# A change to a kernel

A Trainium2 kernel in Tile for eight cores. Each change is traced through the code before it is run; then its result is given, and at the end why.

## The inputs

From the reference program:

~~~python
kernel_name = 'mk_vit_tower_d1_tok_img768_r4_74b49c'
~~~

The reference program's inputs, by name, type and shape, before any split over the cores:

~~~text
x: bfloat16 [64, 3, 224, 224]
L0_tok_w_proj: bfloat16 [768, 192]
L0_tok_b_proj: bfloat16 [192]
L0_tok_ln_gamma: bfloat16 [192]
L0_tok_ln_beta: bfloat16 [192]
L0_attn_w_qkv: bfloat16 [192, 576]
L0_attn_w_proj: bfloat16 [192, 192]
L0_attn_b_proj: bfloat16 [192]
L0_ffn_w1: bfloat16 [12, 192]
L0_ffn_w2: bfloat16 [3072, 12]
L0_ffn_w_mfc: bfloat16 [3072, 192]
L0_ffn_w_proj: bfloat16 [192, 3072]
~~~

## The kernel

This version passes the check below.

~~~python
import concourse.bass as bass
from concourse import mybir
from concourse.kernels.custom_comms.operand import get_peer_info
from concourse.libnrt import PhysicalAddress, logical_to_physical_core_id
F32 = mybir.dt.float32
BF = mybir.dt.bfloat16
HF = mybir.dt.float16
I16 = mybir.dt.int16
U32 = mybir.dt.uint32
A = mybir.AluOpType
AF = mybir.ActivationFunctionType
AX = mybir.AxisListType
PSUM = bass.MemoryType.PSUM
NG = 2
NB = 4
TT = 7
GT = TT * 128
E = 192
NF = 24
NJ = 6
EPS = 1e-5
NTOK = 196.0
KTOP = 768.0
ITERS = 5
TH = 7
TD = 4
def input_shard_spec():
    return {"x": (("core_a", "core_b", "hbm"), None, None, None)}
def kernel(tc, ins, outs):
    nc = tc.nc
    out = outs[0]
    x = ins["x"]
    V, S, G, P = nc.vector, nc.scalar, nc.gpsimd, nc.tensor
    with (
        tc.sbuf_pool(name="const", bufs=1) as cp,
        tc.sbuf_pool(name="grp", bufs=2) as gp,
        tc.sbuf_pool(name="wrk", bufs=3) as wp,
        tc.psum_pool(name="acc", bufs=2) as pa,
        tc.psum_pool(name="rot", bufs=4) as ps,
        tc.psum_pool(name="sel", bufs=1) as pk,
        tc.tile_pool(name="dram", bufs=1, space=bass.MemoryType.DRAM) as dp,
    ):
        cnt = [0]
        def small(dt=F32):
            cnt[0] += 1
            return ps.tile([128, 512 if dt == F32 else 1024], dt, tag="rot", name=f"sm{cnt[0]}")
        def side(dt=F32):
            cnt[0] += 1
            return pa.tile([128, 512 if dt == F32 else 1024], dt, tag="acc", name=f"sd{cnt[0]}")
        def tiny(dt=F32, g=0):
            cnt[0] += 1
            return pk.tile([128, 512 if dt == F32 else 1024], dt, tag=f"sel{g}", name=f"tn{cnt[0]}")
        table = dp.tile([3072, 2 * E], BF, name="table")
        XR = cp.tile([128, 3 * 10752], BF, name="XR")
        X = XR[0:112, 0:10752].rearrange("p (c f) -> p c f", c=3)
        Xp = XR[0:112, 10752:21504].rearrange("p (c w f) -> p c w f", c=3, w=14)
        pT = XR[:, 21504:32256].rearrange("p (k t b j) -> p k t b j", k=6, t=TT, b=8)
        wpj = [XR[:, i * 3072:(i + 1) * 3072].rearrange("p (n t) -> p t n", t=NF) for i in range(2)]
        mT = XR[:, 21504:27648].rearrange("p (t k n) -> p t k n", t=NF, k=2)
        wm = XR[:, 27648:32256].rearrange("p (t e) -> p t e", t=NF)
        wtok = cp.tile([128, 6, E], BF, name="wtok")
        gam = cp.tile([128, E], BF, name="gam")
        bet = cp.tile([128, E], BF, name="bet")
        btok = cp.tile([128, E], BF, name="btok")
        bprj = cp.tile([128, E], BF, name="bprj")
        wqkv = cp.tile([128, 2, 576], BF, name="wqkv")
        wpA = cp.tile([128, E], BF, name="wpA")
        wpB = cp.tile([128, E], BF, name="wpB")
        w1n = cp.tile([12, E], BF, name="w1n")
        w2n = cp.tile([128, 288], BF, name="w2n")
        ids = []
        for dt, nm_ in ((BF, "idb"), (HF, "idh"), (F32, "idf")):
            t = cp.tile([128, 128], dt, name=nm_)
            G.memset(t[:], 0.0)
            G.affine_select(out=t[:], in_=t[:], compare_op=A.not_equal, fill=1.0, base=0,
                            pattern=[[-1, 128]], channel_multiplier=1)
            ids.append(t)
        idb, idh, idf = ids
        epst = cp.tile([128, 1], F32, name="epst")
        V.memset(epst[:], EPS)
        scr = cp.tile([128, 1], F32, name="scr")
        S.activation(out=scr[:], in_=epst[:], func=AF.Sqrt)
        for c in range(3):
            for hf in range(2):
                eng = nc.scalar if hf else nc.sync
                eng.dma_start(out=X[hf * 56:(hf + 1) * 56, c, :],
                              in_=x[hf * 4:hf * 4 + 4, c, :, :].rearrange("b (p y) w -> b p (y w)", y=16))
        warm = cp.tile([128, 512], BF, name="warm")
        V.memset(warm[:], 0.0)
        wps = pa.tile([128, 512], F32, tag="acc", name="wps")
        for i in range(15):
            P.matmul(wps[:], lhsT=warm[:, 0:128], rhs=warm[:], start=True, stop=True)
        G.memset(btok[:], 0.0)
        G.memset(bprj[:], 0.0)
        G.memset(wqkv[0:64, 1, :], 0.0)
        nc.scalar.dma_start(out=wtok[:], in_=ins["L0_tok_w_proj"][:].rearrange("(k p) e -> p k e", p=128))
        nc.sync.dma_start(out=btok[0:1, :], in_=ins["L0_tok_b_proj"][:].unsqueeze(0))
        nc.sync.dma_start(out=gam[:], in_=ins["L0_tok_ln_gamma"][:].partition_broadcast(128))
        nc.sync.dma_start(out=bet[:], in_=ins["L0_tok_ln_beta"][:].partition_broadcast(128))
        nc.sync.dma_start(out=wqkv[:, 0, :], in_=ins["L0_attn_w_qkv"][0:128, :])
        nc.sync.dma_start(out=wqkv[64:128, 1, :], in_=ins["L0_attn_w_qkv"][128:192, :])
        nc.sync.dma_start(out=wpA[:], in_=ins["L0_attn_w_proj"][0:128, :])
        for hh in range(2):
            nc.sync.dma_start(out=wpB[hh * 64:(hh + 1) * 64, :], in_=ins["L0_attn_w_proj"][128:192, :])
        nc.sync.dma_start(out=bprj[0:1, :], in_=ins["L0_attn_b_proj"][:].unsqueeze(0))
        nc.sync.dma_start(out=w1n[:], in_=ins["L0_ffn_w1"][:, :])
        nc.sync.dma_start(out=w2n[:], in_=ins["L0_ffn_w2"][:].rearrange("(n t) j -> n (t j)", t=NF))
        nc.sync.dma_start(out=table[:, 0:E], in_=ins["L0_ffn_w_mfc"][:, :])
        G.memset(pT[:, :, :, :, 28:32].rearrange("p k t b j -> p (k t b) j"), 0.0)
        ones = cp.tile([128, 128], BF, name="ones")
        G.memset(ones[:], 0.0)
        G.memset(ones[0:1, :], 1.0)
        ohf = cp.tile([128, NB], F32, name="ohf")
        G.memset(ohf[:], 1.0)
        G.affine_select(out=ohf[:], in_=ohf[:], compare_op=A.is_ge, fill=0.0, base=0,
                        pattern=[[-32, NB]], channel_multiplier=1)
        G.affine_select(out=ohf[:], in_=ohf[:], compare_op=A.is_ge, fill=0.0, base=27,
                        pattern=[[32, NB]], channel_multiplier=-1)
        oh = cp.tile([128, NB], HF, name="oh")
        V.tensor_copy(oh[:], ohf[:])
        xTs, yAs, yBs, sxs, pls = [], [], [], [], []
        for g in range(NG):
            t = cp.tile([128, 2, GT], HF, name=f"xT{g}")
            G.memset(t[0:64, 1, :], 0.0)
            xTs.append(t)
            t = cp.tile([128, GT], BF, name=f"yA{g}")
            G.memset(t[:], 0.0)
            yAs.append(t)
            t = cp.tile([128, GT], BF, name=f"yB{g}")
            G.memset(t[:], 0.0)
            yBs.append(t)
            t = cp.tile([128, 2, NB], HF, name=f"sx{g}")
            G.memset(t[:], 0.0)
            sxs.append(t)
            t = cp.tile([128, 2, NB], F32, name=f"pl{g}")
            G.memset(t[:], 0.0)
            pls.append(t)
        wmts = []
        for i in range(4):
            t = cp.tile([128, 4, 128], BF, name=f"wmt{i}")
            wmts.append(t)
        w1T = cp.tile([128, 2, 8, 12], F32, name="w1T")
        G.memset(w1T[:], 0.0)
        w2b = cp.tile([96, 3, 128], F32, name="w2b")
        wpT = cp.tile([128, NF, E], BF, name="wpT")
        def prep_small():
            t = tiny(BF)
            P.transpose(out=t[:, 0:12], in_=w1n[:, 0:128], identity=idb[0:12, 0:12])
            P.transpose(out=t[:, 12:24], in_=w1n[:, 64:192], identity=idb[0:12, 0:12])
            V.tensor_copy(w1T[:, 0, :, :], t[:, 0:12].unsqueeze(1).broadcast_to([128, 8, 12]))
            V.tensor_copy(w1T[64:128, 1, :, :], t[64:128, 12:24].unsqueeze(1).broadcast_to([64, 8, 12]))
            t = tiny(BF)
            for q in range(3):
                P.transpose(out=t[0:96, q * 128:(q + 1) * 128], in_=w2n[:, q * 96:(q + 1) * 96], identity=idb[:])
            S.copy(w2b[:], t[0:96, 0:384].rearrange("p (q n) -> p q n", q=3))
        def prep_wp():
            for i in range(6):
                t = side(BF)
                for u in range(4):
                    for k in range(2):
                        P.transpose(out=t[:, u * E + k * 64:u * E + k * 64 + 128], in_=wpj[k][:, 4 * i + u, :],
                                    identity=idb[:])
                S.copy(wpT[:, 4 * i:4 * i + 4, :], t[:, 0:768].rearrange("p (t e) -> p t e", t=4))
                if i % 3 == 2:
                    a, b = 4 * i - 8, 4 * i + 4
                    nc.sync.dma_start(out=table[:, E:2 * E].rearrange("(n t) e -> n t e", t=NF)[:, a:b, :],
                                      in_=wpT[:, a:b, :])
                yield
        def prep_mT():
            for i in range(6):
                t = side(BF)
                for u in range(4):
                    for k in range(2):
                        P.transpose(out=t[:, (2 * u + k) * 128:(2 * u + k + 1) * 128],
                                    in_=wm[:, 4 * i + u, k * 64:k * 64 + 128], identity=idb[:])
                eng = V.tensor_copy if i % 2 else S.copy
                eng(mT[:, 4 * i:4 * i + 4, :, :].rearrange("p t k n -> p (t k n)"), t[:])
                yield
        def rstd_of(mv, n, tag):
            sd = wp.tile([128, n], F32, tag=tag + "sd", name=tag + "sd")
            S.activation(out=sd[:], in_=mv[:, :, 1], func=AF.Sqrt, bias=epst[:])
            rs = wp.tile([128, n], F32, tag=tag + "rs", name=tag + "rs")
            V.reciprocal(rs[:], sd[:])
            nm = wp.tile([128, n], F32, tag=tag + "nm", name=tag + "nm")
            V.scalar_tensor_tensor(out=nm[:], in0=mv[:, :, 0], scalar=-1.0, in1=rs[:], op0=A.mult, op1=A.mult)
            return rs, nm
        def stats(src, mv, k):
            st = wp.tile([128, 6], F32, tag="bst", name="bst")
            V.bn_stats(out=st[:], in_=src)
            V.bn_aggr(out=mv[:, k, :], in_=st[:])
        def patches():
            for c in range(3):
                V.tensor_copy(Xp[:, c, :, :].rearrange("p w (y x) -> p w y x", x=16),
                              X[:, c, :].rearrange("p (y w x) -> p w y x", y=16, w=14))
                for h in range(2):
                    k = c * 2 + h
                    for w in range(2):
                        t = small(BF)
                        for t7 in range(TT):
                            P.transpose(out=t[:, t7 * 112:(t7 + 1) * 112],
                                        in_=Xp[:, c, w * 7 + t7, h * 128:(h + 1) * 128], identity=idb[0:112, 0:112])
                        eng = V.tensor_copy if (2 * k + w) % 3 == 0 else S.copy
                        eng(pT[:, k, :, :, w:28:2],
                            t[:, 0:784].rearrange("p (t b j) -> p t b j", t=TT, b=8))
                        wps = side()
                        P.matmul(wps[0:112, :], lhsT=idb[0:112, 0:112], rhs=X[:, c, 0:512], start=True, stop=True)
                        yield
        def tok(g, h, alloc):
            for u in range(4):
                tl = [t for t in (2 * u, 2 * u + 1) if t < TT]
                n = len(tl)
                z = alloc()
                for i, t in enumerate(tl):
                    zo = z[:, i * E:(i + 1) * E]
                    for k in range(6):
                        P.matmul(zo, lhsT=pT[:, k, t, 4 * g:4 * g + 4, :].rearrange("p b j -> p (b j)"),
                                 rhs=wtok[:, k, :], start=(k == 0), stop=False)
                    P.matmul(zo, lhsT=ones[:], rhs=btok[:], start=False, stop=True)
                mv = wp.tile([128, n, 2], F32, tag=f"mvz{n}", name="mvz")
                for i in range(n):
                    stats(z[:, i * E:(i + 1) * E], mv, i)
                rs, nm = rstd_of(mv, n, f"z{n}")
                hu = h[:, 2 * u:2 * u + n, :]
                for i in range(n):
                    S.activation(out=h[:, 2 * u + i, :], in_=z[:, i * E:(i + 1) * E], func=AF.Identity,
                                 scale=rs[:, i:i + 1], bias=nm[:, i:i + 1])
                eng = G if g else V
                eng.tensor_tensor(out=hu, in0=hu, in1=gam[:].unsqueeze(1).broadcast_to([128, n, E]), op=A.mult)
                eng.tensor_tensor(out=hu, in0=hu, in1=bet[:].unsqueeze(1).broadcast_to([128, n, E]), op=A.add)
                yield
        def norm_T(g, src, xn, xT, alloc):
            for t0, n in ((0, 4), (4, 3)):
                mv = wp.tile([128, n, 2], F32, tag=f"mvn{n}", name="mvn")
                for i in range(n):
                    stats(src[:, t0 + i, :], mv, i)
                rs, nm = rstd_of(mv, n, f"n{n}")
                tp = alloc(HF)
                for i in range(n):
                    if i % 2:
                        S.activation(out=xn[:, t0 + i, :], in_=src[:, t0 + i, :], func=AF.Identity,
                                     scale=rs[:, i:i + 1], bias=nm[:, i:i + 1])
                    else:
                        V.tensor_scalar(out=xn[:, t0 + i, :], in0=src[:, t0 + i, :], scalar1=rs[:, i:i + 1],
                                        scalar2=nm[:, i:i + 1], op0=A.mult, op1=A.add)
                    P.transpose(out=tp[:, i * 128:(i + 1) * 128], in_=xn[:, t0 + i, 0:128], identity=idh[:])
                    P.transpose(out=tp[:, 512 + i * 128:512 + (i + 1) * 128], in_=xn[:, t0 + i, 64:192],
                                identity=idh[:])
                c0, c1 = t0 * 128, (t0 + n) * 128
                S.copy(xT[:, 0, c0:c1], tp[:, 0:n * 128])
                (S.copy if g else V.tensor_copy)(xT[64:128, 1, c0:c1], tp[64:128, 512:512 + n * 128])
                yield
        def toks(xT, kb, b0, nb):
            return xT[:, kb, :].rearrange("p (t b j) -> p t b j", t=TT, b=NB)[:, :, b0:b0 + nb, 0:28]
        def sums(xn, dst, sc, alloc):
            sp = alloc()
            for b, (c0, c1) in enumerate(((0, 128), (64, 192))):
                for t in range(TT):
                    P.matmul(sp[0:c1 - c0, b * NB:(b + 1) * NB], lhsT=xn[:, t, c0:c1], rhs=oh[:],
                             start=(t == 0), stop=(t == TT - 1))
            V.tensor_scalar(out=dst[:, 0, :], in0=sp[:, 0:NB], scalar1=sc, scalar2=None, op0=A.mult)
            V.tensor_scalar(out=dst[64:128, 1, :], in0=sp[64:128, NB:2 * NB], scalar1=sc, scalar2=None, op0=A.mult)
        def attn(g, h, h2, xn, xT):
            def asums():
                sx = sxs[g]
                sums(xn, sx, 1.0, small)
                sqk = small()
                for qk in range(2):
                    for kb in range(2):
                        P.matmul(sqk[:, qk * 6:qk * 6 + 4], lhsT=wqkv[:, kb, qk * E:qk * E + 128], rhs=sx[:, kb, :],
                                 start=(kb == 0), stop=(kb == 1))
                for qk in range(2):
                    for pr in range(2):
                        for kb in range(2):
                            P.matmul(sqk[pr * 64:(pr + 1) * 64, qk * 6 + 4:qk * 6 + 6],
                                     lhsT=wqkv[:, kb, qk * E + 128:(qk + 1) * E], rhs=sx[:, kb, 2 * pr:2 * pr + 2],
                                     start=(kb == 0), stop=(kb == 1))
                ssum = wp.tile([128, 2, 6], F32, tag="ssum", name="ssum")
                V.tensor_copy(ssum[:], sqk[:, 0:12].rearrange("p (a i) -> p a i", a=2))
                ssp = wp.tile([128, 6], F32, tag="ssp", name="ssp")
                V.tensor_tensor(out=ssp[:], in0=ssum[:, 0, :], in1=ssum[:, 1, :], op=A.mult)
                return ssp
            def im(ap, i):
                return ap.rearrange("p (t b j) -> p t b j", t=TT, b=2)[:, :, i, :]
            def mm(pr):
                cnt[0] += 1
                qkv = [small() for _ in range(3)]
                for m in (1, 0, 2):
                    for kb in range(2):
                        if pr < 2:
                            P.matmul(qkv[m][:, 0:392], lhsT=wqkv[:, kb, m * E:m * E + 128], rhs=toks(xT, kb, 2 * pr, 2),
                                     start=(kb == 0), stop=(kb == 1))
                        else:
                            for p2 in range(2):
                                P.matmul(qkv[m][p2 * 64:(p2 + 1) * 64, 0:392], lhsT=wqkv[:, kb, m * E + 128:(m + 1) * E],
                                         rhs=toks(xT, kb, 2 * p2, 2), start=(kb == 0), stop=(kb == 1))
                return [t[:, 0:392] for t in qkv]
            def ew1(pr, q, k, v):
                base = 2 * pr
                k2 = wp.tile([128, 392], BF, tag="k2", name="k2")
                jk = wp.tile([128, 392], BF, tag="jk", name="jk")
                for i in range(2):
                    S.activation(out=im(k2[:], i), in_=im(k, i), func=AF.Square,
                                 accum_out=ssq[:, 1, base + i:base + i + 1])
                for i in range(2):
                    S.activation(out=im(jk[:], i), in_=im(q, i), func=AF.Square,
                                 accum_out=ssq[:, 0, base + i:base + i + 1])
                y1 = wp.tile([128, 392], BF, tag="y1", name="y1")
                V.tensor_tensor(out=y1[:], in0=q, in1=k2[:], op=A.mult)
                return y1
            def ew2(pr, v, y1):
                base = 2 * pr
                sl = slice(base, base + 2)
                pp = wp.tile([128, 2, 2], F32, tag="pp", name="pp")
                S.activation(out=pp[:], in_=ssq[:, :, sl], func=AF.Sqrt)
                t1 = wp.tile([128, 2], F32, tag="t1", name="t1")
                V.scalar_tensor_tensor(out=t1[:], in0=pp[:, 0, :], scalar=NTOK, in1=pp[:, 1, :], op0=A.mult, op1=A.mult)
                V.tensor_tensor(out=t1[:], in0=t1[:], in1=ssp[:, sl], op=A.add)
                V.tensor_tensor(out=t1[:], in0=t1[:], in1=pp[:, 1, :], op=A.mult)
                sc = wp.tile([128, 2], F32, tag="sc", name="sc")
                V.reciprocal(sc[:], t1[:])
                vs = wp.tile([128, 392], BF, tag="vs", name="vs")
                for i in range(2):
                    S.activation(out=im(vs[:], i), in_=im(v, i), func=AF.Copy, scale=sc[:, i:i + 1])
                v4 = vs[:].rearrange("p (t b j) -> p t b j", t=TT, b=2)
                y4 = y1[:].rearrange("p (t b j) -> p t b j", t=TT, b=2)
                for p2 in range(2):
                    if pr < 2 and p2:
                        continue
                    r = slice(0, 128) if pr < 2 else slice(p2 * 64, (p2 + 1) * 64)
                    b0 = 2 * pr if pr < 2 else 2 * p2
                    dst = (yA if pr < 2 else yB)[r, :].rearrange("p (t b j) -> p t b j", t=TT, b=NB)
                    V.tensor_tensor(out=dst[:, :, b0:b0 + 2, 0:28], in0=v4[r], in1=y4[r], op=A.mult)
            yA, yB = yAs[g], yBs[g]
            ssq = wp.tile([128, 2, 6], F32, tag="ssq", name="ssq")
            a0 = mm(0)
            yield
            y0 = ew1(0, *a0)
            yield
            a1 = mm(1)
            yield
            ssp = asums()
            yield
            y1_ = ew1(1, *a1)
            yield
            ew2(0, a0[2], y0)
            yield
            a2 = mm(2)
            yield
            ew2(1, a1[2], y1_)
            yield
            y2_ = ew1(2, *a2)
            yield
            ew2(2, a2[2], y2_)
            yield
            for u in range(4):
                tl = [t for t in (2 * u, 2 * u + 1) if t < TT]
                n = len(tl)
                z = small()
                for i, t in enumerate(tl):
                    zo = z[:, i * E:(i + 1) * E]
                    P.matmul(zo, lhsT=yA[:, t * 128:(t + 1) * 128], rhs=wpA[:], start=True, stop=False)
                    P.matmul(zo, lhsT=yB[:, t * 128:(t + 1) * 128], rhs=wpB[:], start=False, stop=False)
                    if u % 2:
                        P.matmul(zo, lhsT=idh[:], rhs=h[:, t, :], start=False, stop=False)
                    P.matmul(zo, lhsT=ones[:], rhs=bprj[:], start=False, stop=True)
                zv = z[:, 0:n * E].rearrange("p (t e) -> p t e", t=n)
                if u % 2:
                    S.copy(h2[:, 2 * u:2 * u + n, :], zv)
                else:
                    V.tensor_tensor(out=h2[:, 2 * u:2 * u + n, :], in0=zv, in1=h[:, 2 * u:2 * u + n, :], op=A.add)
                yield
        def topk(g, xn, idxl, NI, mkf):
            pl = pls[g]
            sums(xn, pl, 1.0 / NTOK, lambda: tiny(g=g))
            yield
            rp = tiny(g=g)
            for b in range(2):
                P.matmul(rp[0:96, 0:NB], lhsT=w1T[:, b, :, :].rearrange("p c j -> p (c j)"), rhs=pl[:, b, :],
                         start=(b == 0), stop=(b == 1))
            rl = wp.tile([96, 8, NB], F32, tag=f"rl{g}", name="rl", bufs=2)
            V.scalar_tensor_tensor(out=rl[:], in0=rp[0:96, 0:NB].unsqueeze(1).broadcast_to([96, 8, NB]), scalar=0.0,
                                   in1=kmask[:], op0=A.max, op1=A.mult)
            yield
            cps = tiny(g=g)
            for q in range(3):
                P.matmul(cps[q * 32:(q + 1) * 32, 0:128], lhsT=rl[:].rearrange("p c b -> p (c b)"), rhs=w2b[:, q, :],
                         start=True, stop=True)
            s12 = wp.tile([96, 2], F32, tag=f"s12{g}", name="s12", bufs=2)
            jka = wp.tile([96, 128], BF, tag=f"jka{g}", name="jka", bufs=2)
            S.activation(out=jka[:], in_=cps[0:96, 0:128], func=AF.Copy, accum_out=s12[:, 0:1])
            S.activation(out=jka[:], in_=cps[0:96, 0:128], func=AF.Square, accum_out=s12[:, 1:2])
            ck = wp.tile([96, 128], F32, tag=f"ck{g}", name="ck", bufs=2)
            V.tensor_tensor(out=ck[:], in0=cps[0:96, 0:128], in1=tbi[:], op=A.add)
            yield
            mo = tiny(g=g)
            P.matmul(mo[0:96, 0:2], lhsT=bonesf[:], rhs=s12[:], start=True, stop=True)
            yield
            mu = wp.tile([96, 2], F32, tag=f"mu{g}", name="mu", bufs=2)
            V.tensor_scalar(out=mu[:], in0=mo[0:96, 0:2], scalar1=1.0 / 3072, scalar2=None, op0=A.mult)
            mq = wp.tile([96, 1], F32, tag=f"mq{g}", name="mq", bufs=2)
            V.scalar_tensor_tensor(out=mq[:], in0=mu[:, 0:1], scalar=-1.0, in1=mu[:, 0:1], op0=A.mult, op1=A.mult)
            vr = wp.tile([96, 1], F32, tag=f"vr{g}", name="vr", bufs=2)
            V.scalar_tensor_tensor(out=vr[:], in0=mu[:, 1:2], scalar=1.00001, in1=mq[:], op0=A.mult, op1=A.add)
            sd = wp.tile([96, 1], F32, tag=f"tsd{g}", name="tsd", bufs=2)
            S.activation(out=sd[:], in_=vr[:], func=AF.Sqrt, bias=tiny_eps[:])
            lo = wp.tile([96, 1], F32, tag=f"lo{g}", name="lo", bufs=2)
            V.scalar_tensor_tensor(out=lo[:], in0=sd[:], scalar=-0.5777, in1=mu[:, 0:1], op0=A.mult, op1=A.add)
            th = wp.tile([96, TH], F32, tag=f"th{g}", name="th", bufs=2)
            V.scalar_tensor_tensor(out=th[:], in0=cks[:, 0, :], scalar=sd[:], in1=lo[:].broadcast_to([96, TH]),
                                   op0=A.mult, op1=A.add)
            ks = wp.tile([96, ITERS, TH], F32, tag=f"ks{g}", name="ks", bufs=2)
            V.tensor_scalar(out=ks[:], in0=cks[:], scalar1=sd[:], scalar2=None, op0=A.mult)
            jnk = wp.tile([96, 128], BF, tag=f"jnk{g}", name="jnk", bufs=2)
            step = None
            for it in range(ITERS):
                last = it == ITERS - 1
                cn = wp.tile([96, TH], BF, tag=f"cn{g}", name="cn", bufs=2)
                for k in range(TD, TH):
                    with nc.allow_low_precision(reason="integers up to 128 are exact in bf16"):
                        S.activation(out=jka[:], in_=ck[:], func=AF.Sign, scale=-1.0, bias=th[:, k:k + 1],
                                     accum_out=cn[:, k:k + 1])
                for k in range(TD):
                    V.tensor_scalar(out=jnk[:], in0=ck[:], scalar1=th[:, k:k + 1], scalar2=0.0, op0=A.is_ge, op1=A.add,
                                    accum_out=cn[:, k:k + 1])
                cs = tiny(g=g)
                P.matmul(cs[0:96, 0:TD], lhsT=bones[:].rearrange("p t b -> p (t b)"), rhs=cn[:, 0:TD],
                         start=True, stop=True)
                P.matmul(cs[0:96, TD:TH], lhsT=nbones[:], rhs=cn[:, TD:TH], start=True, stop=True)
                if step is not None:
                    lo2 = wp.tile([96, 1], F32, tag=f"lo{g}", name="lo", bufs=2)
                    V.scalar_tensor_tensor(out=lo2[:], in0=ks[:, it - 1, 0:1], scalar=step[:], in1=lo[:],
                                           op0=A.mult, op1=A.add)
                    lo = lo2
                if not last:
                    bs = wp.tile([96, TH], F32, tag=f"bs{g}", name="bs", bufs=2)
                    V.tensor_scalar(out=bs[:], in0=ks[:, it + 1, :], scalar1=lo[:], scalar2=None, op0=A.add)
                yield
                ix = wp.tile([96, 1], F32, tag=f"ix{g}", name="ix", bufs=2)
                jn2 = wp.tile([96, TH], F32, tag=f"jn2{g}", name="jn2", bufs=2)
                V.scalar_tensor_tensor(out=jn2[:], in0=cs[0:96, 0:TH], scalar=1.0, in1=kth[:], op0=A.mult, op1=A.is_ge,
                                       accum_out=ix[:])
                if not last:
                    th = wp.tile([96, TH], F32, tag=f"th{g}", name="th", bufs=2)
                    V.scalar_tensor_tensor(out=th[:], in0=ks[:, it, 0:1].broadcast_to([96, TH]), scalar=ix[:], in1=bs[:],
                                           op0=A.mult, op1=A.add)
                else:
                    lo2 = wp.tile([96, 1], F32, tag=f"lo{g}", name="lo", bufs=2)
                    V.scalar_tensor_tensor(out=lo2[:], in0=ks[:, it, 0:1], scalar=ix[:], in1=lo[:], op0=A.mult, op1=A.add)
                    lo = lo2
                step = ix
            mk = wp.tile([96, 128], BF, tag=f"mk{g}", name="mk", bufs=2)
            V.tensor_scalar(out=mk[:], in0=ck[:], scalar1=lo[:], scalar2=None, op0=A.is_ge)
            mp = tiny(g=g)
            P.matmul(mp[:, 0:100], lhsT=mk[:], rhs=crh[:], start=True, stop=True)
            rk = mp[:, 128:224]
            P.matmul(rk, lhsT=mk[:], rhs=tri[:], start=True, stop=False)
            rc = wp.tile([128, NB], BF, tag=f"rc{g}", name="rc", bufs=2)
            V.tensor_copy(rc[:], mp[:, 96:100])
            P.matmul(rk, lhsT=lst[:], rhs=rc[:].unsqueeze(1).broadcast_to([128, NF, NB]), start=False, stop=True)
            mkT = wp.tile([128, 96], BF, tag=f"mkT{g}", name="mkT", bufs=2)
            S.copy(mkT[:], mp[:, 0:96])
            yield
            if mkf is not None:
                V.scalar_tensor_tensor(out=mkf[:], in0=rk, scalar=KTOP - 0.5, in1=mkT[:], op0=A.is_lt, op1=A.mult)
            p1 = wp.tile([128, NF, NI], I16, tag=f"p1{NI}", name="p1", bufs=1)
            V.scalar_tensor_tensor(out=p1[:], in0=rk.rearrange("p (t b) -> p t b", b=NB)[:, :, 0:NI], scalar=32.0,
                                   in1=mkT[:].rearrange("p (t b) -> p t b", b=NB)[:, :, 0:NI], op0=A.add, op1=A.mult)
            ai = wp.tile([128, NF * NI, 2], I16, tag=f"ai{NI}", name="ai", bufs=1)
            V.tensor_scalar(out=ai[:], in0=p1[:].rearrange("p t b -> p (t b)").unsqueeze(2).broadcast_to([128, NF * NI, 2]),
                            scalar1=31, scalar2=None, op0=A.bitwise_and)
            bi = wp.tile([128, NF, NI], I16, tag=f"bi{NI}", name="bi", bufs=1)
            V.tensor_scalar(out=bi[:], in0=p1[:], scalar1=5, scalar2=None, op0=A.logical_shift_right)
            lp = tiny(g=g)
            H = NF // 2
            for hf in range(2):
                Boh = wp.tile([128, H, 24, NI], HF, tag=f"Boh{hf}{NI}", name="Boh", bufs=1)
                Aoh = wp.tile([128, H * NI, 32], HF, tag=f"Aoh{hf}{NI}", name="Aoh", bufs=1)
                V.tensor_tensor(out=Boh[:], in0=bi[:, hf * H:(hf + 1) * H, :].unsqueeze(2).broadcast_to([128, H, 24, NI]),
                                in1=ioB[:, :, 0:NI].unsqueeze(1).broadcast_to([128, H, 24, NI]), op=A.is_equal)
                V.tensor_tensor(out=Boh[:], in0=Boh[:],
                                in1=fid[:, hf * H:(hf + 1) * H, 0:NI].unsqueeze(2).broadcast_to([128, H, 24, NI]), op=A.mult)
                V.tensor_tensor(out=Aoh[:].rearrange("p i (a d) -> p i a d", d=2),
                                in0=ai[:, hf * H * NI:(hf + 1) * H * NI, :].unsqueeze(2).broadcast_to([128, H * NI, 16, 2]),
                                in1=ioA[:].rearrange("p (a d) -> p a d", d=2).unsqueeze(1).broadcast_to([128, H * NI, 16, 2]),
                                op=A.is_equal)
                for t in range(H):
                    P.matmul(lp[0:32 * NI, 0:24 * NI], lhsT=Aoh[:, NI * t:NI * t + NI, :].rearrange("p i a -> p (i a)"),
                             rhs=Boh[:, t, :, :].rearrange("p b i -> p (b i)"), start=(hf == 0 and t == 0),
                             stop=(hf == 1 and t == H - 1))
            yield
            lv = lp[:, 0:24 * NI].rearrange("p (q j i) -> p q j i", q=4, j=NJ)
            for i in range(NI):
                for q in range(4):
                    src = lv[i * 32:(i + 1) * 32, q, :, i]
                    dst = idxl[q * 32:(q + 1) * 32, i, :]
                    V.tensor_scalar(out=dst, in0=src, scalar1=1536.0, scalar2=None, op0=A.add)
            yield
        def gather(idxl, imgs):
            n = len(imgs)
            for j in range(NJ):
                gt = gp.tile([128, n, 2 * E], BF, tag=f"G{n}", name="G", bufs=14 if n == 2 else NJ)
                for i, b in enumerate(imgs):
                    G.indirect_dma_start(out=gt[:, i, :], out_offset=None, in_=table[:, :],
                                         in_offset=bass.IndirectOffsetOnAxis(ap=idxl[:, b, j:j + 1], axis=0))
                yield gt
        def place(imgs):
            if len(imgs) == 2:
                return [(c, c % 2, 4 * (c // 2) + u, u // 2, u % 2) for u in range(4) for c in range(4)
                        if 4 * (c // 2) + u < TT]
            return [(c, 0, 2 * c + u, 0, u) for u in range(2) for c in range(4) if 2 * c + u < TT]
        def ffn_init(imgs, h2, acc=None):
            if acc is None:
                acc = [pa.tile([128, 512], F32, tag="acc", name=f"acc{k}") for k in range(len(imgs))]
            for c, i, t7, k, u in place(imgs):
                P.matmul(acc[k][c * 32:(c + 1) * 32, u * E:(u + 1) * E], lhsT=idh[:, imgs[i] * 32:(imgs[i] + 1) * 32],
                         rhs=h2[:, t7, :], start=(u == 0), stop=False, skip_group_check=True, tile_position=(0, c * 32))
            return acc
        def ffn_proj(imgs, acc, hid, ws, last):
            for c, i, t7, k, u in place(imgs):
                P.matmul(acc[k][c * 32:c * 32 + 28, u * E:(u + 1) * E], lhsT=hid[:, i, t7 * 28:(t7 + 1) * 28], rhs=ws[i],
                         start=False, stop=last, skip_group_check=True, tile_position=(0, c * 32))
        def ffn_out(imgs, acc, O):
            if len(imgs) == 1:
                V.tensor_copy(O[:, 0:E], acc[0][:, 0:E])
                S.copy(O[0:96, E:2 * E], acc[0][0:96, E:2 * E])
            else:
                V.tensor_copy(O[:, 0:2 * E], acc[0][:, 0:2 * E])
                S.copy(O[0:64, 2 * E:4 * E], acc[1][0:64, 0:2 * E])
                S.copy(O[64:128, 2 * E:3 * E], acc[1][64:128, 0:E])
        def sparse_steps(base, imgs, h2, xT, gts, O, done):
            n = len(imgs)
            cell = {}
            def T(j):
                gt = gts[j]
                wmt = wmts[(base + j) % 4]
                t = small(BF)
                for k in range(2):
                    for i in range(n):
                        P.transpose(out=t[:, (n * k + i) * 128:(n * k + i + 1) * 128], in_=gt[:, i, 64 * k:64 * k + 128],
                                    identity=idb[:])
                V.tensor_copy(wmt[:, 0:2 * n, :].rearrange("p k f -> p (k f)"), t[:, 0:n * 256])
            def M(j):
                wmt = wmts[(base + j) % 4]
                hid = cell[j] = wp.tile([128, n, 196], BF, tag=f"hid{n}", name="hid", bufs=5)
                f = small()
                for i in range(n):
                    for kb in range(2):
                        P.matmul(f[:, i * 196:(i + 1) * 196], lhsT=wmt[:, n * kb + i, :],
                                 rhs=toks(xT, kb, imgs[i], 1)[:, :, 0, :], start=(kb == 0), stop=(kb == 1))
                S.activation(out=hid[:].rearrange("p i n -> p (i n)"), in_=f[:, 0:n * 196], func=AF.Relu)
            def R(j):
                if j == 0:
                    cell["acc"] = ffn_init(imgs, h2)
                ffn_proj(imgs, cell["acc"], cell[j], [gts[j][:, i, E:2 * E] for i in range(n)], j == NJ - 1)
                if j == NJ - 1:
                    ffn_out(imgs, cell["acc"], O)
                    done()
            return [(T, M, R, j) for j in range(NJ)]
        def dense_pre(b, xT, hu):
            for t in range(0, NF, 2):
                f = small()
                for u in range(2):
                    for kb in range(2):
                        P.matmul(f[:, u * 196:(u + 1) * 196], lhsT=mT[:, t + u, kb, :], rhs=toks(xT, kb, b, 1)[:, :, 0, :],
                                 start=(kb == 0), stop=(kb == 1))
                S.activation(out=hu[t][0][:, hu[t][1]:hu[t][1] + 2, :], in_=f[:, 0:392].rearrange("p (t n) -> p t n", t=2), func=AF.Relu)
                yield
        def dense_steps(b, h2, hu, mkf, O, bank, done):
            cell = {}
            mk = mkf[:].rearrange("p (t b) -> p t b", b=NB)
            def M(t):
                hid = cell[t] = wp.tile([128, 2, 196], BF, tag="hid2", name="hid", bufs=5)
                for u in range(2):
                    src = hu[t + u][0][:, hu[t + u][1], :]
                    if u:
                        S.activation(out=hid[:, u, :], in_=src, func=AF.Copy, scale=mk[:, t + u, b:b + 1])
                    else:
                        V.tensor_scalar(out=hid[:, u, :], in0=src, scalar1=mk[:, t + u, b:b + 1], scalar2=None, op0=A.mult)
            def R(t):
                if t == 0:
                    cell["acc"] = ffn_init([b], h2, [tiny(g=bank)])
                for u in range(2):
                    ffn_proj([b], cell["acc"], cell[t][:, u:u + 1, :], [wpT[:, t + u, :]], t + u == NF - 1)
                if t == NF - 2:
                    ffn_out([b], cell["acc"], O)
                    done()
            return [(M, R, None, t) for t in range(0, NF, 2)]
        def staged(steps, lags):
            n = (len(steps) + 1) // 2
            for k in range(n + lags[-1]):
                for stage, lag in enumerate(lags):
                    if 0 <= k - lag < n:
                        for i in range(2 * (k - lag), min(2 * (k - lag) + 2, len(steps))):
                            steps[i][stage](steps[i][3])
                    yield
        def urgent(ge):
            while True:
                with tc.high_priority():
                    try:
                        next(ge)
                    except StopIteration:
                        return
                yield
        def merge(gens, plan):
            for c in plan:
                next(gens[c], None)
            for ge in gens.values():
                for _ in ge:
                    pass
        def run(*gens):
            gens = list(gens)
            while gens:
                for ge in list(gens):
                    try:
                        next(ge)
                    except StopIteration:
                        gens.remove(ge)
        recv = XR[0:112, 0:7 * NG * TT * E].rearrange("p (r g f) -> p r g f", r=7, g=NG)
        ov = out[:, :, :].rearrange("(r g i) (q t) e -> (i q) r g (t e)", g=NG, i=NB, t=TT)
        UNITS = (((0, 1), (2, 3)), ((2,), (3,), (0, 1)))
        PLAN = "kpkpkpkpkpppkpppkpppkppskppssskppppppkpssskkgddsssddddsssddddsssddddddddddddsssdd"
        DENSE = ((1, (2,)), (1, (3,)))
        st = []
        for g in range(NG):
            d = dict(h=gp.tile([128, TT, E], HF, tag="h", name="h"), h2=gp.tile([128, TT, E], HF, tag="h2", name="h2"),
                     xn=gp.tile([128, TT, E], HF, tag="xn", name="xn"), xm=gp.tile([128, TT, E], HF, tag="xm", name="xm"),
                     idxl=gp.tile([128, NB, NJ], U32, tag="idxl", name="idxl"),
                     O={u: gp.tile([128, 2 * len(u) * E], BF, tag=f"O{u[0]}", name="O") for u in UNITS[g]})
            st.append(d)
        def front1(g, alloc):
            d = st[g]
            yield from tok(g, d["h"], alloc)
            yield from norm_T(g, d["h"], d["xn"], xTs[g], alloc)
        def front2(g):
            d = st[g]
            yield from attn(g, d["h"], d["h2"], d["xn"], xTs[g])
            yield from norm_T(g, d["h2"], d["xm"], xTs[g], small)
        def phys(arm, r):
            lg = arm.logical - arm.logical % 8 + r
            return PhysicalAddress.from_phys(logical_to_physical_core_id(lg, arm.node_id_4), node_id=arm.node_id_4)
        def pieces(unit):
            n = len(unit)
            w = 2 * n * E
            return [(b, (c * n + i) * 32, c * w, min(w, TT * E - c * w)) for i, b in enumerate(unit) for c in range(4 // n)]
        def deliver(cc, k, g, units, first):
            imgs = sorted(b for u in units for b in u)
            i0, i1 = imgs[0], imgs[-1] + 1
            for arm in tc.SwitchCoreId([mybir.EngineType.Pool, mybir.EngineType.SP], n=512):
                rank = arm.logical % 8
                if rank == 0:
                    if first:
                        cc.wait_entry_barrier(synchronizes=[recv])
                    for u in units:
                        for b, p0, c0, w in pieces(u):
                            nc.sync.dma_start(out=ov[b * 28:(b + 1) * 28, 0, g, c0:c0 + w], in_=st[g]["O"][u][p0:p0 + 28, 0:w])
                    np_ = sum(len(pieces(u)) for u in units)
                    tot = np_ * sum(bin(get_peer_info(phys(arm, r), arm.pa).peer_dma_mask).count("1") for r in range(1, 8))
                    cc.wait_inc(cc.sems[k], tot, acquire=[recv[i0 * 28:i1 * 28, :, g, :]])
                    nc.sync.dma_start(out=ov[i0 * 28:i1 * 28, 1:8, g, :], in_=recv[i0 * 28:i1 * 28, :, g, :])
                else:
                    dst = phys(arm, 0)
                    pi = get_peer_info(arm.pa, dst)
                    for u in units:
                        for b, p0, c0, w in pieces(u):
                            cc.remote_dma(recv[b * 28:(b + 1) * 28, rank - 1, g, c0:c0 + w], st[g]["O"][u][p0:p0 + 28, 0:w],
                                          remote_sem=cc.sems[k], pid=dst.pnc, routing_id=dst.rid,
                                          dma_engine_mask=pi.peer_dma_mask)
        run(patches())
        run(front1(0, small))
        def later(n, ge):
            for _ in range(n):
                yield
            yield from ge
        run(front2(0), later(2, front1(1, side)))
        pb4 = cp.tile([96, NB], F32, name="pb4")
        V.tensor_reduce(out=pb4[:], in_=idf[0:96, 0:96].rearrange("p (t b) -> p b t", b=NB), axis=AX.X, op=A.add)
        bones = cp.tile([96, 24, NB], BF, name="bones")
        G.tensor_copy(bones[:], pb4[:].unsqueeze(1).broadcast_to([96, 24, NB]))
        crh = cp.tile([96, 100], BF, name="crh")
        G.tensor_copy(crh[:, 0:96], idf[0:96, 0:96])
        G.tensor_copy(crh[:, 96:100], pb4[:])
        tri = cp.tile([96, 96], BF, name="tri")
        G.affine_select(out=tri[:], in_=bones[:].rearrange("p t b -> p (t b)"), compare_op=A.is_gt, fill=0.0, base=0,
                        pattern=[[1, 96]], channel_multiplier=-1)
        lst = cp.tile([128, 128], BF, name="lst")
        G.memset(lst[:], 1.0)
        G.affine_select(out=lst[:], in_=lst[:], compare_op=A.is_gt, fill=0.0, base=0,
                        pattern=[[1, 128]], channel_multiplier=-1)
        pc8 = cp.tile([96, 8], F32, name="pc8")
        V.tensor_reduce(out=pc8[:], in_=idf[0:96, 0:96].rearrange("p (c j) -> p c j", j=12), axis=AX.X, op=A.add)
        kmask = cp.tile([96, 8, NB], F32, name="kmask")
        G.tensor_copy(kmask[:], pc8[:].unsqueeze(2).broadcast_to([96, 8, NB]))
        io7 = cp.tile([96, TH], F32, name="io7")
        G.iota(io7[:], pattern=[[1, TH]], base=1, channel_multiplier=0, allow_small_or_imprecise_dtypes=True)
        cks = cp.tile([96, ITERS, TH], F32, name="cks")
        for it in range(ITERS):
            G.tensor_scalar(out=cks[:, it, :], in0=io7[:], scalar1=2.3105 / (TH + 1) ** (it + 1), scalar2=None, op0=A.mult)
        tiny_eps = cp.tile([96, 1], F32, name="tiny_eps")
        G.memset(tiny_eps[:], 1e-36)
        kth = cp.tile([96, TH], F32, name="kth")
        G.memset(kth[:, 0:TD], KTOP - 0.5)
        G.memset(kth[:, TD:TH], KTOP - 0.5 - 1536.0)
        nbones = cp.tile([96, 96], BF, name="nbones")
        G.tensor_scalar(out=nbones[:], in0=bones[:].rearrange("p t b -> p (t b)"), scalar1=-0.5, scalar2=None, op0=A.mult)
        bonesf = cp.tile([96, 96], F32, name="bonesf")
        G.tensor_copy(bonesf[:], bones[:].rearrange("p t b -> p (t b)"))
        tbi = cp.tile([96, 128], F32, name="tbi")
        G.iota(tbi[:], pattern=[[96, 128]], base=0, channel_multiplier=1, allow_small_or_imprecise_dtypes=True)
        G.tensor_scalar(out=tbi[:], in0=tbi[:], scalar1=-1e-25, scalar2=None, op0=A.mult)
        ioA = cp.tile([128, 32], I16, name="ioA")
        G.iota(ioA[:], pattern=[[1, 32]], base=0, channel_multiplier=0)
        ioB = cp.tile([128, 24, NB], I16, name="ioB")
        G.iota(ioB[:], pattern=[[1, 24], [0, NB]], base=1, channel_multiplier=0)
        fid = cp.tile([128, NF, NB], HF, name="fid")
        fidf = cp.tile([128, NF, NB], F32, name="fidf")
        G.iota(fidf[:], pattern=[[1, NF], [0, NB]], base=-1536, channel_multiplier=NF, allow_small_or_imprecise_dtypes=True)
        G.tensor_copy(fid[:], fidf[:])
        prep_small()
        for k in range(2):
            nc.sync.dma_start(out=XR[:, k * 3072:(k + 1) * 3072], in_=ins["L0_ffn_w_proj"][64 * k:64 * k + 128, :])
        nc.sync.dma_start(out=wm[:, :, :], in_=ins["L0_ffn_w_mfc"][:, :].rearrange("(n t) e -> n t e", t=NF))
        mkf = [None, cp.tile([128, 96], F32, name="mkf")]
        run(urgent(topk(0, st[0]["xm"], st[0]["idxl"], 4, mkf[0])), front2(1))
        run(prep_wp())
        run(prep_mT())
        hux = cp.tile([128, 14, 196], BF, name="hux")
        hud = [XR[:, 18816:18816 + 12 * 196].rearrange("p (t n) -> p t n", n=196),
               XR[:, 27648:27648 + 22 * 196].rearrange("p (t n) -> p t n", n=196)]
        hus = {}
        for (g, u), hd, n, x0 in zip(DENSE, hud, (12, 22), (0, 12)):
            hus[g, u] = [(hd, t) if t < n else (hux, t - n + x0) for t in range(NF)]
        with tc.collective(replica_groups=[list(range(8))], shared_outs=[recv], sems=6) as cc:
            sparse = [(g, u) for g in range(NG) for u in UNITS[g] if (g, u) not in DENSE]
            gts = {}
            made = [0]
            def fin(g, u):
                k = made[0]
                made[0] += 1
                deliver(cc, k, g, (u,), k == 0)
            def steps_of(g, u, bank=0):
                O = st[g]["O"][u]
                done = lambda: fin(g, u)
                if (g, u) in DENSE:
                    return dense_steps(u[0], st[g]["h2"], hus[g, u], mkf[g], O, bank, done)
                return sparse_steps(sparse.index((g, u)) * NJ, u, st[g]["h2"], xTs[g], gts.setdefault((g, u), []), O, done)
            def fetch(group):
                for g, u in sparse:
                    if g == group:
                        gts.setdefault((g, u), []).extend(gather(st[g]["idxl"], u))
                return
                yield
            gens = {
                "k": urgent(topk(1, st[1]["xm"], st[1]["idxl"], 2, mkf[1])),
                "p": (None for g, u in DENSE for _ in dense_pre(u[0], xTs[g], hus[g, u])),
                "g": fetch(1),
                "s": staged([x for g, u in sparse for x in steps_of(g, u)], (0, 1, 2)),
                "d": staged([x for n, (g, u) in enumerate(DENSE) for x in steps_of(g, u, n)], (0, 1)),
            }
            run(fetch(0))
            with tc.manual_schedule(engines={mybir.EngineType.PE}):
                merge(gens, PLAN)
~~~

## The check

Each version is built for the chip and then run in the instruction-level simulator with its race detector on. The run must end, and the outputs must be finite and agree with the reference within bounds. A version can fail by a data race, a semaphore race, a deadlock, NaN or inf, wrong values, a read of memory that it has not written, or a refusal by the build. The simulator fills memory that was never written with NaN and refuses most reads of bytes that still belong to an earlier tile. Tile gives a tile its slot at its first write; tiles of one tag take their slots in the order in which the code first writes them, while other ready work may be reordered; a deadlock over slots is found when the kernel is built. The race detector takes semaphore waits and drains, with what follows from them, as order. Queue order serves between TensorE's matmuls and transposes, except in the row-tile case below; on another engine it does not order a compute instruction's write after an earlier compute instruction's read, whatever the distance. It also counts as data races, when nothing orders them, two engines on one PSUM bank and 32-partition quadrant, reads included; two matmuls from different row tiles of one tiling mode into one bank and quadrant; and two Pool instructions in which different Q7 cores both read or both write the same 16 partitions, the cores being counted from each operand's start partition. A wait on an engine's compute instruction covers its earlier compute instructions. Most reads of SBUF or PSUM bytes last written under another tensor's name are refused, padding included.

## Change 1, to the kernel above

~~~diff
--- before.py
+++ after.py
@@ -618,7 +618,7 @@
         recv = XR[0:112, 0:7 * NG * TT * E].rearrange("p (r g f) -> p r g f", r=7, g=NG)
         ov = out[:, :, :].rearrange("(r g i) (q t) e -> (i q) r g (t e)", g=NG, i=NB, t=TT)
         UNITS = (((0, 1), (2, 3)), ((2,), (3,), (0, 1)))
-        PLAN = "kpkpkpkpkpppkpppkpppkppskppssskppppppkpssskkgddsssddddsssddddsssddddddddddddsssdd"
+        PLAN = "kppkppkppkppkpppkppssskpssskpppksssppkppppsssppkkgddddsssddddsssdddddddsssddddsssdd"
         DENSE = ((1, (2,)), (1, (3,)))
         st = []
         for g in range(NG):
@@ -720,7 +720,7 @@
             nc.sync.dma_start(out=XR[:, k * 3072:(k + 1) * 3072], in_=ins["L0_ffn_w_proj"][64 * k:64 * k + 128, :])
         nc.sync.dma_start(out=wm[:, :, :], in_=ins["L0_ffn_w_mfc"][:, :].rearrange("(n t) e -> n t e", t=NF))
         mkf = [None, cp.tile([128, 96], F32, name="mkf")]
-        run(urgent(topk(0, st[0]["xm"], st[0]["idxl"], 4, mkf[0])), front2(1))
+        run(topk(0, st[0]["xm"], st[0]["idxl"], 4, mkf[0]), front2(1))
         run(prep_wp())
         run(prep_mT())
         hux = cp.tile([128, 14, 196], BF, name="hux")
~~~

### Trace

1. Hunk one replaces `PLAN`, the string that `merge(gens, PLAN)` walks. It alters how often `k`, `p`, `s` and `d` are advanced before and after the single `g`. Touched through it: `gts`, `idxl`, tags `rot`, `acc`, `sel0`, `sel1`, `G2`, `hid2`, and the PE order fixed by `manual_schedule`. Hunk two drops `urgent(...)` around `topk(0, ...)`. The trace order of `run` is unchanged and only priority changes; it touches tags `sel0` and `rot` and the `wrk` tags.

2. Hunk two first: can losing `tc.high_priority()` break an order? `urgent` yields once per inner yield, so the interleaving of `topk(0)` with `front2(1)` is unchanged up to the final exhausted round. Every `topk(0)` tile is either suffixed `{g}` or has a tag no other code writes between (`p14`, `ai4`, `bi4`, `Boh..4`, `Aoh..4`). Its PSUM is `sel0`, while `front2(1)` uses `rot` through `small`. Dependencies and slot releases are still derived from the accesses. That closes.

3. Generator lengths, by hand. `topk` yields after sums, `rl`, `cps` and `mo`, five times in the loop, then after `mk`, `lp` and the `idxl` writes, which is twelve. The `idxl` writes therefore run in the twelfth `k`. `dense_pre` yields 12 times per dense unit, so `p` has 24. `s` has 18 steps (three sparse units times NJ = 6), taken in pairs: `n = (len(steps) + 1) // 2` = 9, plus lag 2, gives 11 advances. `d` has 24 steps, n = 12, plus 1, giving 13.

4. Are the twelve `k` complete before `g`? In the new plan the `k`s are four in `kpp`, one in `kppp`, then those before the four `sss` runs and the remaining `p`s, then `kk`: twelve. `idxl` of group 1 is then written by `V.tensor_scalar(out=dst, ...)` before `gather` reads it. That side holds. The `p`s come to about 24 before `g`, so `hu` is written before `dense_steps` reads it.

5. Next, `s` before `g`. The new string holds four runs of `sss` before `kkg`, which is twelve advances. `staged` at advance a runs k = a - 1 and calls stage T on steps `2 * (k - lag)` and the one after.
 - First advance: k = 0, T on steps 0 and 1, unit (0,(0,1)). Its `gts` was filled by `run(fetch(0))`.
 - Fourth advance: k = 3, T on 6 and 7, unit (0,(2,3)), also filled.
 - Sixth advance: k = 5, T on 10 and 11, the last of group 0.
 - Seventh advance: k = 6, T on 12 and 13, which is unit (1,(0,1)) with j = 0 and 1.

6. Does anything fill the third list by then? `steps_of` passes `gts.setdefault((g, u), [])`, an empty list. Only `fetch(1)` extends it, through `if g == group`, and that generator is entry `"g"`, advanced at the plan's only `g`. `run(fetch(0))` skips group 1. T's first line is `gt = gts[j]`, so `gts[0]` on an empty list raises an IndexError while the kernel is being traced. `next(gens[c], None)` absorbs only StopIteration. Twelve advances would suit one step per advance, but the pairing halves the room to six.

7. Other places, briefly. `hid2` has five buffers. One `s` advance writes two while two earlier ones and two of `d` may live. The matmuls of M need no `hid`, so PE goes on to R of the earlier pair and frees a slot. That closes.

8. `G2` has 14 buffers for 18 tiles. The late gathers wait on R of group 0's steps 0 to 3, which does not depend on group 1's gathers. `recv` covers XR columns 0 to 18816, clear of `mT` and of `hud`, which starts at 18816. The first `deliver`, at the fifth `s` advance (R of step 5), also precedes `g`; `cc.wait_inc` for rank 0 waits on remote sends that do not need group 1's gathers.

9. Weighing: hunk two and the pool pressure show no fault. The one finding is independent of any schedule: the seventh `s` comes before `g`, and T indexes a list that only `g` fills. The forecast is that the kernel fails to build, before the simulator starts. The remaining doubt is the hand count of letters in the plan; with six or fewer `s` before `g` the change would be expected to pass.

Verdict before the run: the build refuses it (chance of passing: 42 in 100).

### Result

The version passed the check.

## Why change 1 passed

A near version read memory that it had not written, or went out of bounds:

~~~text
concourse.bass_interp.WorkerFailure: Worker process crashed during simulation: 1 (exit code 1), 2 (exit code 1), 3 (exit code 1), 4 (exit code 1), 5 (exit code 1), 6 (exit code 1), 7 (exit code 1), 8 (exit code 1)
Worker 1 raised RuntimeError: Attempt to read data for sbuf tensor idxl_234 (id: 54) accessed memory that's uninitialized
(The other workers' errors are in this exception's `raised`, and on stderr.)
~~~

From that version to this one:

~~~diff
--- before.py
+++ after.py
@@ -619,5 +619,5 @@
         ov = out[:, :, :].rearrange("(r g i) (q t) e -> (i q) r g (t e)", g=NG, i=NB, t=TT)
         UNITS = (((0, 1), (2, 3)), ((2,), (3,), (0, 1)))
-        PLAN = "kppkppkppkppkpppkppssskpssskpppksssppkppppsssppkgddddsssddddsssdddddddsssddddsssdd"
+        PLAN = "kppkppkppkppkpppkppssskpssskpppksssppkppppsssppkkgddddsssddddsssdddddddsssddddsssdd"
         DENSE = ((1, (2,)), (1, (3,)))
         st = []
~~~

The place most easily broken is the order of `k` against `g`. `topk` has 12 yields: four up to `mo`, five in the loop, then after `mkT`, after the `lp` matmuls and after the `idxl` writes. `V.tensor_scalar(out=dst, ...)` into `idxl` therefore runs in the twelfth `k`. The new `PLAN` has exactly 12 before `g`, the last two in `kkg`, so `indirect_dma_start` is traced after its offsets are written.

The near version has `ppkg`, eleven `k`s. There `g` gathers first, and the last advance comes only in `merge`'s closing drain. Its message, `idxl_234` uninitialized, fits that; it does not name the group, but group 1 is the likely one, since `run(fetch(0))` follows the whole of `topk(0, ...)`.

On the `s` side, `yield` in `staged` stands level with `if 0 <= k - lag < n`, inside the stage loop, so `sss` is one round. Twelve `s` before `g` are rounds 0 to 3, and T reaches steps 0 to 7, all of group 0. Group 1's step 12 comes in round 6, after `g`. `p` is advanced 25 times against 24 yields. The deciding rule, that Python trace order puts the writer before the reader, comes from the code; the message confirms it.

On a chip. No chip run of this version is shown, and a pass in the simulator leaves that open.

The trace in hindsight. Step 3 went wrong: "gives 11 advances" assumed one `yield` per `k`. The printed indentation puts `yield` inside `for stage, lag in enumerate(lags)`, so `s` has 33 advances and `d` 26. Steps 5 and 6 built the IndexError on that.

The original plan would have exposed it: it has seven `s` before its own `g` and passes, so by the trace's count it would already have failed. The passing version does not have the named fault.

Step 8's first `deliver` "at the fifth `s` advance" is also false. R of step 5 falls in round 4, after `g`. Nor does `cc.wait_inc` itself wait there: by default it only declares that the semaphore will gain a count, and it is rank 0's later read of `recv`, named in `acquire=`, that waits for it. Step 7's six contending `hid2` tiles is too low: after the run of seven `d`, up to eight may contend for five slots, though PE still reaches R of the earlier pair. Step 4's `k` count was right; its "about 24" `p` is 25.

To carry over. When a plan string that steps generators is changed, count the yields each generator really makes, from the indentation of `yield`, and test that count on the passing plan before blaming the new one. Then check that the writer's last needed advance comes before the reader's letter.
